# A change to a kernel

A Trainium2 kernel in raw Bass. Each change is traced through the code before it is run; then its result is given, and at the end why.

## The inputs

From the reference program:

~~~python
kernel_name = 'mk_xattn_ffn_d1_seqx_r8_0f091e'
~~~

The reference program's inputs, by name, type and shape:

~~~text
x: float32 [2, 512, 128]
ctx_1024: float32 [2, 77, 128]
mask_Bx1xSxS2_ik1: int32 [2, 1, 512, 77]
L0_xattn_Wv: float32 [8, 8]
L0_xattn_Wk: float32 [8, 8]
L0_xattn_Wq: float32 [8, 8]
L0_xattn_Wo: float32 [128, 128]
L0_xattn_bo: float32 [128]
L0_ffn_router_w: float32 [8, 128]
L0_ffn_w_fc: float32 [8, 512, 128]
L0_ffn_w_proj: float32 [8, 128, 512]
L0_ffn_shared_fc: float32 [512, 128]
L0_ffn_shared_proj: float32 [128, 512]
~~~

## The kernel

This version passes the check below. Parts that the changes do not touch are left out, as marked.

~~~python
from contextlib import ExitStack
import concourse.bass as bass
from concourse import mybir
F32 = mybir.dt.float32
F32R = mybir.dt.float32r
BF16 = mybir.dt.bfloat16
I32 = mybir.dt.int32
ALU = mybir.AluOpType
ACT = mybir.ActivationFunctionType
AX_X = mybir.AxisListType.X
P = 128
B, S, D = 2, 512, 128
NT = B * S // P
TB = S // P
H, HD = 16, 8
SK = 77
SKP = 80
UH = H // 2
JH = 4
NU = NT * 2
UPB = TB * 2
CH = UH * SKP // P
NE = 8
NN = NE + 1
FF = 512
FT = FF // P
BPN = B * FT
NB = NN * BPN
LAG = FT
TLAG = 3
PNR = 4
WARM = 4
EPS = 1e-5
MASKED = -1e20
SCALE = 1.0 / float(D) ** 0.5
SMALL = 3 * HD
def xattn_moe(nc, x, ctx_t, mask, small, wo_r, bo, w_all, out):
    ctx = ExitStack()
    with ctx:
        def sb(name, shape, dt):
            return ctx.enter_context(nc.sbuf_tensor(name, shape, dt))
        def sem(name):
            return ctx.enter_context(nc.semaphore(name))
        root_dram = nc.dram_tensor("root_dram", (NE, B * S), F32).ap()
        x_sb = sb("x_sb", [P, NT, D], F32)
        ctx_sb = sb("ctx_sb", [P, B * SK], F32)
        mask_sb = sb("mask_sb", [P, NT, SK], I32)
# ... lines 48 to 52 left out
        head_mask = sb("head_mask", [P, H], F32)
        warm = sb("warm", [P, 512], BF16)
        minus_half = sb("minus_half", [P, TB], F32)
        plus_half = sb("plus_half", [P, TB * NE], F32)
        prio = sb("prio", [P, NE], F32)
        stats = sb("stats", [P, 2, NT, 6], F32)
        mv = sb("mv", [P, 2, NT, 2], F32)
# ... lines 60 to 73 left out
        mask_bias = sb("mask_bias", [P, NT, SK], BF16)
# ... lines 75 to 94 left out
        comb = sb("comb", [P, B, TB, NE], F32)
        root = sb("root", [P, B, TB, NE], F32)
# ... lines 97 to 110 left out
        ps = ctx.enter_context(nc.psum_tensor("ps", [P, 8, 512], F32))
        PROB_BANK = (4, 5)
        Y_BANK = (4, 5)
        PV_BANK, MISC_BANK = 6, 7
        X_BANK = (6, 7, 4, 5)
        x_in = [sem("x_in0"), sem("x_in1")]
        ctx_in, mask_in, small_in, wo_in, bo_in = (sem(n) for n in (
            "ctx_in", "mask_in", "small_in", "wo_in", "bo_in"))
        w_in = [sem("w_in0"), sem("w_in1")]
        root_in = [[sem(f"root_in{q}{h}") for h in range(B)] for q in range(2)]
        root_out = [sem("root_out0"), sem("root_out1")]
# ... lines 122 to 125 left out
        bias_ready, xbo_ready, vblk_t_ready = sem("bias_ready"), sem("xbo_ready"), sem("vblk_t_ready")
# ... lines 127 to 138 left out
        logit_done, logit_read, rexp_done, comb_done, root_done, root_t_done, root_t_read = (
            sem(n) for n in ("logit_done", "logit_read", "rexp_done", "comb_done", "root_done",
                             "root_t_done", "root_t_read"))
        w_hi_done, w_lo_done = sem("w_hi_done"), sem("w_lo_done")
        xs_done, xs_hi_done, xs_lo_done = sem("xs_done"), sem("xs_hi_done"), sem("xs_lo_done")
        up_done, relu_done, square_done, hid_hi_done, hid_lo_done, down_done = (sem(n) for n in (
            "up_done", "relu_done", "square_done", "hid_hi_done", "hid_lo_done", "down_done"))
        y_read, y_t_done, y_ready = sem("y_read"), sem("y_t_done"), sem("y_ready")
        def at_least(eng, s, n):
            if not isinstance(n, int) or n > 0:
                eng.wait_ge(s, n)
        def heads_of(bank):
            return ps[:, bank, 0:JH * SK].rearrange("p (j k) -> p j k", k=SK)
        def slot_of(n):
            return (n + 1) % 2
        block = ctx.enter_context(nc.Block())
        @block.sync
        def _(sp):
            x_v = x.rearrange("(t p) d -> p t d", p=P)
            sp.dma_start(x_sb[:, 0:TB, :], x_v[:, 0:TB, :]).then_inc(x_in[0], 16)
            sp.dma_start(mask_sb[:, :, :], mask.rearrange("(t p) k -> p t k", p=P)).then_inc(mask_in, 16)
            sp.dma_start(x_sb[:, TB:NT, :], x_v[:, TB:NT, :]).then_inc(x_in[1], 16)
            sp.dma_start(wo_sb[:, :], wo_r).then_inc(wo_in, 16)
            sp.dma_start(bo_sb[:, :], bo.partition_broadcast(P)).then_inc(bo_in, 16)
            for n in range(2):
                sp.dma_start(w_raw[:, slot_of(n), :], w_all[n, :, :]).then_inc(w_in[slot_of(n)], 16)
            def load_w(n, slot):
                at_least(sp, w_lo_done, n - 1)
                sp.dma_start(w_raw[:, slot, :], w_all[n, :, :]).then_inc(w_in[slot], 16)
            def load_root(n, slot, h):
                at_least(sp, xs_done, 2 * (n - 1) + h - 3)
                sp.dma_start(root_b[:, slot, h, :],
                             root_dram[n - 1, h * S:(h + 1) * S].partition_broadcast(P))\
                  .then_inc(root_in[slot][h], 16)
            load_w(2, 1)
            for h in range(B):
                sp.wait_ge(root_t_read, h + 1)
                sp.dma_start(root_dram.rearrange("e (b t p) -> b t e p", b=B, t=TB)[h, :, :, :],
                             root_t[:, h, :]).then_inc(root_out[h], 16)
                sp.wait_ge(root_out[h], 16)
                load_root(1, 0, h)
                load_root(2, 1, h)
            for n in range(3, NN):
                load_w(n, slot_of(n))
                for h in range(B):
                    load_root(n, slot_of(n), h)
            out_v = out.rearrange("(t p) d -> p t d", p=P)
            for h in range(B):
                sp.wait_ge(y_ready, h + 1)
                sp.dma_start(out_v[:, h * TB:(h + 1) * TB, :], y_out[:, h * TB:(h + 1) * TB, :])\
                  .then_inc(out_done, 16)
            sp.wait_ge(out_done, 16 * B)
        @block.gpsimd
        def _(pool):
            steps = [0]
            def link(ins):
                steps[0] += 1
                ins.then_inc(pool_step, 1)
                pool.wait_ge(pool_step, steps[0])
# ... lines 198 to 206 left out
            def root_inverse(i, which, g):
                pool.wait_ge(var_ready, i + 1)
                pool.tensor_tensor(rstd[:, which, g * TB:(g + 1) * TB], var_eps[:, which, g * TB:(g + 1) * TB],
                                   minus_half[:, :], ALU.pow).then_inc(rstd_ready, 1)
            root_inverse(0, 0, 0)
            pool.wait_ge(ident_ready, 1)
            pool.tensor_copy(ident_bf[:, :], ident[:, :]).then_inc(ident_ready, 1)
            pool.wait_ge(mask_in, 16)
            pool.tensor_scalar(mask_bias[:, :, :], mask_sb[:, :, :], 0.0, MASKED, ALU.is_equal, ALU.mult)\
                .then_inc(bias_ready, 1)
            root_inverse(1, 0, 1)
            for i in range(NE):
                last = pool.memset(prio[:, i:i + 1], float(NE - i))
# ... lines 220 to 222 left out
            def normalise(k):
                pool.wait_ge(rec_done, k + 1)
                at_least(pool, pt_done, 2 * (k - PNR + 1))
                pool.tensor_tensor(prob_n[:, k % PNR, :, 0:SK], prob[:, k % 2, :, :],
                                   s_rec[:, k % 2, :].unsqueeze(2).broadcast_to([P, UH, SK]),
                                   ALU.mult).then_inc(norm_done, 1)
            def v_blocks(b):
                pool.wait_ge(kv_read, 2)
                pool.tensor_tensor(vblk_t[:, b, :, 0:SK], v_t[:, b, :].unsqueeze(1).broadcast_to([P, H, SK]),
                                   head_mask[:, :].unsqueeze(2).broadcast_to([P, H, SK]),
                                   ALU.mult).then_inc(vblk_t_ready, 1)
            def split_lo(n, slot):
                pool.wait_ge(w_hi_done, n + 1)
                pool.tensor_tensor(w_lo[:, slot, :], w_raw[:, slot, :], w_hi[:, slot, :].bitcast(F32),
                                   ALU.subtract).then_inc(w_lo_done, 1)
            def key_blocks_low(half):
                pool.wait_ge(kq_split, 2)
                heads = slice(half * UH, half * UH + UH)
                pool.tensor_tensor(kblk_lo[:, 1, heads, :],
                                   kq_lo[:, 1, :].bitcast(F32).unsqueeze(1).broadcast_to([P, UH, SK]),
                                   head_mask[:, heads].unsqueeze(2).broadcast_to([P, UH, SK]), ALU.mult)\
                    .then_inc(kblk_lo1_ready, 1)
            for k in range(NU):
                normalise(k)
                if k in (5, 6):
                    key_blocks_low(k - 5)
                if k in (0, 2):
                    v_blocks(k // 2)
                if k == 4:
                    pool.wait_ge(bo_in, 16)
                    pool.wait_ge(x_in[0], 16)
                    pool.wait_ge(x_in[1], 16)
                    pool.tensor_tensor(x_bo[:, :, :], x_sb[:, :, :],
                                       bo_sb[:, :].unsqueeze(1).broadcast_to([P, NT, D]), ALU.add)\
                        .then_inc(xbo_ready, 1)
                if k in (8, 10):
                    split_lo((k - 8) // 2, slot_of((k - 8) // 2))
                if k == 14:
                    root_inverse(2, 1, 0)
            pool.wait_ge(comb_done, 1)
            link(pool.memset(plus_half[:, :], 0.5))
            pool.tensor_tensor(root[:, 0, :, :].rearrange("p t e -> p (t e)"),
                               comb[:, 0, :, :].rearrange("p t e -> p (t e)"),
                               plus_half[:, :], ALU.pow).then_inc(root_done, 1)
            root_inverse(3, 1, 1)
            def scale_x(n, slot, turn, h):
                m = 2 * (n - 1) + h
                pool.wait_ge(root_in[slot][h], 16 * turn)
                at_least(pool, xs_lo_done, m - 1)
                pool.tensor_tensor(xs[:, h, :], xn2_t[:, h, :], root_b[:, slot, h, :], ALU.mult)\
                    .then_inc(xs_done, 1)
            scale_x(1, 0, 1, 0)
            scale_x(1, 0, 1, 1)
            for n in range(1, NN - 1):
                for h in range(B):
                    scale_x(n + 1, slot_of(n + 1), (n + 2) // 2, h)
                split_lo(n + 1, slot_of(n + 1))
        @block.scalar
        def _(act):
            act.dma_start(small_sb[:, :],
                          bass.AP(tensor=small.tensor, offset=0, ap=[[0, H], [SMALL, HD], [1, SMALL]]))\
                .then_inc(small_in, 16)
            act.dma_start(ctx_sb[:, :], ctx_t).then_inc(ctx_in, 16)
            act.wait_ge(kv_done, 1)
            act.activation(k_t[:, :], ps[:, PROB_BANK[0], 0:B * SK], ACT.Copy).then_inc(kv_read, 1)
            act.activation(v_t[:, :, :].rearrange("p b k -> p (b k)"),
# ... lines 289 to 293 left out
            def exps(k):
                act.wait_ge(sub_done, k + 1)
                at_least(act, norm_done, k - 1)
                act.activation(prob[:, k % 2, :, :], s_sub[:, k % 2, :, :], ACT.Exp, scale=SCALE)\
                    .then_inc(exp_done, 1)
            def read_transposed(k):
                b, half, qt = k // UPB, k % UPB // TB, k % TB
                if b > 0:
                    act.wait_ge(pv_half, half + 1)
                at = 0
                for i, cnt in enumerate((3, CH - 3)):
                    act.wait_ge(pt_done, 2 * k + i + 1)
                    act.activation(prob_t[:, half, at:at + cnt, qt * P:(qt + 1) * P],
                                   ps[:, PROB_BANK[i], 0:cnt * P].rearrange("p (c q) -> p c q", q=P),
                                   ACT.Copy).then_inc(pt_read, 1)
                    at += cnt
            def read_attn(b):
                act.wait_ge(pv_half, 2 * b + 2)
                if b > 0:
                    act.wait_ge(proj_o, b)
                act.activation(attn_t[:, :], ps[:, PV_BANK, :], ACT.Copy).then_inc(attn_read, 1)
            def read_xn2(b):
                act.wait_ge(xt2_done, TB * (b + 1))
                act.activation(xn2_t[:, b, :], ps[:, MISC_BANK, :], ACT.Copy).then_inc(xn2_read, 1)
            def split_hi(n, slot, turn):
                act.wait_ge(w_in[slot], 16 * turn)
                at_least(act, down_done, BPN * (n - 1))
                act.activation(w_hi[:, slot, :], w_raw[:, slot, :], ACT.Copy).then_inc(w_hi_done, 1)
            def router_exp(b):
                act.wait_ge(logit_read, b + 1)
                act.activation(r_exp[:, b, :, :], r_exp[:, b, :, :], ACT.Exp).then_inc(rexp_done, 1)
            for k in range(NU + TLAG):
                if k == 14:
                    read_attn(0)
                if k < NU:
                    exps(k)
# ... lines 330 to 339 left out
                    read_transposed(k - TLAG)
                if k in (8, 9):
                    split_hi(k - 8, slot_of(k - 8), 1)
                if k == 17:
                    read_xn2(0)
            def relu(n, h, f):
                i = BPN * n + FT * h + f
                act.wait_ge(up_done, i + 1)
                at_least(act, square_done, i - 1)
                act.activation(hid_r[:, f % 2, :], ps[:, f, :], ACT.Relu).then_inc(relu_done, 1)
            def square(n, h, f):
                i = BPN * n + FT * h + f
                act.wait_ge(relu_done, i + 1)
                at_least(act, hid_lo_done, i - 3)
                act.activation(hid[:, f, :], hid_r[:, f % 2, :], ACT.Square).then_inc(square_done, 1)
            def read_root(b):
                act.wait_ge(root_t_done, b + 1)
                act.activation(root_t[:, b, :], ps[0:TB * NE, MISC_BANK, 0:P], ACT.Copy).then_inc(root_t_read, 1)
            relu(0, 0, 0)
            router_exp(0)
            relu(0, 0, 1)
            square(0, 0, 0)
            square(0, 0, 1)
            read_attn(1)
            relu(0, 0, 2)
            square(0, 0, 2)
            relu(0, 0, 3)
            square(0, 0, 3)
            read_xn2(1)
            relu(0, 1, 0)
            router_exp(1)
            relu(0, 1, 1)
            square(0, 1, 0)
            read_root(0)
            relu(0, 1, 2)
            square(0, 1, 1)
            relu(0, 1, 3)
            square(0, 1, 2)
            for n in range(1, NN):
                for h in range(B):
                    for f in range(FT):
                        relu(n, h, f)
                        if f > 0:
                            square(n, h, f - 1)
                        elif h > 0:
                            square(n, h - 1, FT - 1)
                        else:
                            square(n - 1, B - 1, FT - 1)
                        if (h, f) == (0, 3) and n < NN - 1:
                            split_hi(n + 1, slot_of(n + 1), (n + 1) // 2 + 1)
                        if (n, h, f) == (1, 0, 1):
                            act.wait_ge(comb_done, 2)
                            act.activation(root[:, 1, :, :], comb[:, 1, :, :], ACT.Sqrt).then_inc(root_done, 1)
                        if (n, h, f) == (1, 0, 2):
                            read_root(1)
            square(NN - 1, B - 1, FT - 1)
            for h in range(B):
                act.wait_ge(down_done, NB if h else NB - FT)
                act.activation(y_t[:, h, :], ps[:, Y_BANK[h], :], ACT.Copy).then_inc(y_read, 1)
        @block.vector
        def _(dve):
            steps = [0]
            def link(ins):
                steps[0] += 1
                ins.then_inc(dve_step, 1)
                dve.wait_ge(dve_step, steps[0])
            def layer_norm_stats(which, src, g):
                for t in range(g * TB, (g + 1) * TB):
                    last = dve.bn_stats(stats[:, which, t, :], src[:, t, :])
                link(last)
                for t in range(g * TB, (g + 1) * TB):
                    last = dve.bn_aggr(mv[:, which, t, :], stats[:, which, t, :])
                link(last)
                dve.tensor_scalar(var_eps[:, which, g * TB:(g + 1) * TB], mv[:, which, g * TB:(g + 1) * TB, 1],
                                  EPS, None, ALU.add).then_inc(var_ready, 1)
            def layer_norm_apply(i, which, src, dst, g):
                dve.wait_ge(rstd_ready, i + 1)
                for t in range(g * TB, (g + 1) * TB):
                    dve.tensor_scalar(dst[:, t, :], src[:, t, :], mv[:, which, t, 0:1],
                                      rstd[:, which, t:t + 1], ALU.subtract, ALU.mult).then_inc(xn_ready, 1)
# ... lines 420 to 462 left out
            def probs_sum(k):
                dve.wait_ge(exp_done, k + 1)
                dve.tensor_reduce(s_sum[:, k % 2, :], prob[:, k % 2, :, :], AX_X, ALU.add).then_inc(sum_done, 1)
            def probs_rec(k):
                dve.wait_ge(sum_done, k + 1)
                at_least(dve, norm_done, k - 1)
                dve.reciprocal(s_rec[:, k % 2, :], s_sum[:, k % 2, :]).then_inc(rec_done, 1)
            def residual(b):
                dve.wait_ge(proj_o, b + 1)
                dve.wait_ge(xbo_ready, 1)
                dve.tensor_tensor(x2[:, b * TB:(b + 1) * TB, :],
                                  ps[:, MISC_BANK, :].rearrange("p (t d) -> p t d", d=D),
                                  x_bo[:, b * TB:(b + 1) * TB, :], ALU.add).then_inc(x2_done, 1)
                dve.wait_ge(x2_done, b + 1)
            def split_x2(b):
                dve.wait_ge(xn2_read, b + 1)
                dve.tensor_copy(x2_hi[:, b, :], xn2_t[:, b, :]).then_inc(x2_hi_done, 1)
                dve.wait_ge(x2_hi_done, b + 1)
                dve.tensor_tensor(x2_lo[:, b, :], xn2_t[:, b, :], x2_hi[:, b, :].bitcast(F32), ALU.subtract)\
                    .then_inc(x2_lo_done, 1)
            for k in range(NU + 1):
# ... lines 484 to 503 left out
                    dve.wait_ge(xn_hi_done, TB + 1)
                    dve.tensor_tensor(xn_lo[:, 1, :], ps[:, PV_BANK, :], xn_hi[:, 1, :].bitcast(F32),
                                      ALU.subtract).then_inc(xn_lo_done, 1)
                if k == 15:
                    residual(0)
                    layer_norm_stats(1, x2, 0)
                if k == 16:
                    layer_norm_apply(2, 1, x2, xn2, 0)
            split_x2(0)
            def router_sub(b):
                dve.wait_ge(logit_done, b + 1)
                logits = ps[:, (MISC_BANK, PV_BANK)[b], 0:TB * NE].rearrange("p (t e) -> p t e", e=NE)
                link(dve.tensor_reduce(r_s[:, 0, :], logits, AX_X, ALU.max))
                dve.tensor_tensor(r_exp[:, b, :, :], logits,
                                  r_s[:, 0, :].unsqueeze(2).broadcast_to([P, TB, NE]), ALU.subtract)\
                    .then_inc(logit_read, 1)
            def over_experts(a):
                return a.unsqueeze(2).broadcast_to([P, TB, NE])
            def router_top2(b):
                dve.wait_ge(rexp_done, b + 1)
                order = prio[:, :].unsqueeze(1).broadcast_to([P, TB, NE])
                link(dve.tensor_reduce(r_s[:, 0, :], r_exp[:, b, :, :], AX_X, ALU.add))
                link(dve.reciprocal(r_s[:, 1, :], r_s[:, 0, :]))
                link(dve.tensor_tensor(r_p[:, :, :], r_exp[:, b, :, :], over_experts(r_s[:, 1, :]), ALU.mult))
                link(dve.tensor_reduce(r_s[:, 2, :], r_p[:, :, :], AX_X, ALU.max))
                link(dve.tensor_tensor(r_a[:, :, :], r_p[:, :, :], over_experts(r_s[:, 2, :]), ALU.is_equal))
                link(dve.tensor_tensor(r_a[:, :, :], r_a[:, :, :], order, ALU.mult))
                link(dve.tensor_reduce(r_s[:, 3, :], r_a[:, :, :], AX_X, ALU.max))
                link(dve.tensor_tensor(r_b[:, :, :], r_a[:, :, :], over_experts(r_s[:, 3, :]), ALU.is_equal))
                link(dve.scalar_tensor_tensor(r_a[:, :, :], r_b[:, :, :], -2.0, r_p[:, :, :], ALU.mult, ALU.add))
                link(dve.tensor_reduce(r_s[:, 4, :], r_a[:, :, :], AX_X, ALU.max))
                link(dve.tensor_tensor(r_a[:, :, :], r_a[:, :, :], over_experts(r_s[:, 4, :]), ALU.is_equal))
                link(dve.tensor_tensor(r_a[:, :, :], r_a[:, :, :], order, ALU.mult))
                link(dve.tensor_reduce(r_s[:, 5, :], r_a[:, :, :], AX_X, ALU.max))
                link(dve.tensor_tensor(r_a[:, :, :], r_a[:, :, :], over_experts(r_s[:, 5, :]), ALU.is_equal))
                link(dve.tensor_tensor(r_s[:, 6, :], r_s[:, 2, :], r_s[:, 4, :], ALU.add))
                link(dve.tensor_scalar(r_s[:, 6, :], r_s[:, 6, :], 1e-9, None, ALU.max))
                link(dve.reciprocal(r_s[:, 7, :], r_s[:, 6, :]))
                link(dve.tensor_tensor(r_a[:, :, :], r_a[:, :, :], r_b[:, :, :], ALU.add))
                link(dve.tensor_tensor(r_c[:, :, :], r_p[:, :, :], over_experts(r_s[:, 7, :]), ALU.mult))
                dve.tensor_tensor(comb[:, b, :, :], r_c[:, :, :], r_a[:, :, :], ALU.mult).then_inc(comb_done, 1)
            def hid_high(n, h, f):
                i = BPN * n + FT * h + f
                dve.wait_ge(square_done, i + 1)
                at_least(dve, down_done, i - 3)
                dve.tensor_copy(hid_hi[:, f, :], hid[:, f, :]).then_inc(hid_hi_done, 1)
            def hid_low(n, h, f):
                i = BPN * n + FT * h + f
                dve.wait_ge(hid_hi_done, i + 1)
                dve.tensor_tensor(hid_lo[:, f, :], hid[:, f, :], hid_hi[:, f, :].bitcast(F32),
                                  ALU.subtract).then_inc(hid_lo_done, 1)
            def split_xs(n, h):
                m = 2 * (n - 1) + h
                dve.wait_ge(xs_done, m + 1)
                if not isinstance(n, int) or n > 1:
                    dve.wait_ge(up_done, FT * (2 * n + h - 1))
                dve.tensor_copy(xs_hi[:, h, :], xs[:, h, :]).then_inc(xs_hi_done, 1)
                dve.wait_ge(xs_hi_done, m + 1)
                dve.tensor_tensor(xs_lo[:, h, :], xs[:, h, :], xs_hi[:, h, :].bitcast(F32), ALU.subtract)\
                    .then_inc(xs_lo_done, 1)
            dve.wait_ge(const_ready, 1)
            router_sub(0)
            router_top2(0)
            hid_high(0, 0, 0)
            hid_high(0, 0, 1)
            hid_low(0, 0, 0)
            hid_low(0, 0, 1)
            residual(1)
            layer_norm_stats(1, x2, 1)
            hid_high(0, 0, 2)
            layer_norm_apply(3, 1, x2, xn2, 1)
            hid_low(0, 0, 2)
            hid_high(0, 0, 3)
            hid_low(0, 0, 3)
            split_x2(1)
            router_sub(1)
            hid_high(0, 1, 0)
            router_top2(1)
            hid_high(0, 1, 1)
            hid_low(0, 1, 0)
            split_xs(1, 0)
            hid_high(0, 1, 2)
            hid_low(0, 1, 1)
            hid_high(0, 1, 3)
            hid_low(0, 1, 2)
            for n in range(1, NN):
                for h in range(B):
                    for f in range(FT):
                        hid_high(n, h, f)
                        if f > 0:
                            hid_low(n, h, f - 1)
                        elif h > 0:
                            hid_low(n, h - 1, FT - 1)
                        else:
                            hid_low(n - 1, B - 1, FT - 1)
                        if (n, h, f) == (1, 0, 1):
                            split_xs(1, 1)
                        if f == FT - 1 and n < NN - 1:
                            split_xs(n + 1, h)
            hid_low(NN - 1, B - 1, FT - 1)
            for h in range(B):
                dve.wait_ge(y_t_done, h + 1)
# ... lines 606 to 609 left out
        def _(pe):
            def three(out_ap, w, wl, m, ml, start, stop):
                pe.matmul(out_ap, lhsT=w, rhs=m, start=start, stop=False)
                pe.matmul(out_ap, lhsT=w, rhs=ml, start=False, stop=False)
                return pe.matmul(out_ap, lhsT=wl, rhs=m, start=False, stop=stop)
# ... lines 615 to 619 left out
            def bd_of(i):
                return bd[:, i, :, :].rearrange("p h e -> p (h e)")
# ... lines 622 to 627 left out
            def transpose_x(i, src, g, bank, done):
                for t in range(TB):
                    pe.wait_ge(xn_ready, TB * i + t + 1)
                    pe.transpose(ps[:, bank, t * P:(t + 1) * P], src[:, g * TB + t, :], ident[:, :])\
                        .then_inc(done, 1)
# ... lines 633 to 642 left out
            def scores(k):
                b, half, qt = k // UPB, k % UPB // TB, k % TB
                if k < TB:
                    pe.wait_ge(xn_lo_done, k + 1)
                if b == 0 and qt == 0:
                    pe.wait_ge(kblk_hi_ready, half + 1)
                    pe.wait_ge(kblk_lo_ready, half + 1)
                if b > 0 and qt == 0:
                    pe.wait_ge(kblk_hi_ready, 2 + half + 1)
                    pe.wait_ge(kblk_lo1_ready, half + 1)
                if k == UPB:
                    pe.wait_ge(xn_lo_done, TB + 1)
                at_least(pe, sub_done, k - 1)
                for i in range(2):
                    g = 2 * half + i
                    dst = heads_of(2 * (k % 2) + i)
                    q = slice(qt * P, (qt + 1) * P)
                    pe.matmul(dst, lhsT=ident_bf[:, :],
                              rhs=mask_bias[:, b * TB + qt, :].unsqueeze(1).broadcast_to([P, JH, SK]),
                              start=True, stop=False)
                    heads = slice(g * JH, (g + 1) * JH)
                    last = three(dst, xn_hi[:, b, q], xn_lo[:, b, q],
                                 kblk_hi[:, b, heads, :], kblk_lo[:, b, heads, :], False, True)
                last.then_inc(score_done, 1)
# ... lines 667 to 677 left out
            def pv(b, c):
                half = c // CH
                if c % CH == 0:
                    pe.wait_ge(pt_read, 2 * (UPB * b + TB * (half + 1)))
                    pe.wait_ge(vblk_ready, 5)
                    if b > 0 and c == 0:
                        pe.wait_ge(attn_read, b)
                ins = pe.matmul(ps[:, PV_BANK, :], lhsT=vblk[:, b * 2 * CH + c, :],
                                rhs=prob_t[:, half, c % CH, :], start=(c == 0), stop=(c == 2 * CH - 1))
                if c % CH == CH - 1:
                    ins.then_inc(pv_half, 1)
            def project_out(b):
                pe.wait_ge(attn_read, b + 1)
                if b == 0:
                    pe.wait_ge(wo_in, 16)
                    pe.wait_ge(vblk_ready, 5)
                else:
                    pe.wait_ge(logit_read, b)
                for t in range(TB):
                    last = pe.matmul(ps[:, MISC_BANK, t * P:(t + 1) * P], lhsT=attn_t[:, t * P:(t + 1) * P],
                                     rhs=wo_sb[:, 0:D], start=True, stop=True)
                last.then_inc(proj_o, 1)
            pv_at = {7: (0, (0, 1)), 8: (0, (2, 3)), 9: (0, (4,)), 11: (0, (5, 6)), 12: (0, (7, 8)), 13: (0, (9,)),
                     15: (1, (0, 1)), 16: (1, (2, 3)), 17: (1, (4,))}
            for k in range(NU + TLAG):
                if k < NU:
                    scores(k)
# ... lines 705 to 728 left out
                        pv(b, c)
                if k == 15:
                    project_out(0)
                if k == 17:
                    pe.wait_ge(x2_done, 1)
                    transpose_x(2, xn2, 0, MISC_BANK, xt2_done)
            def logits(b):
                pe.wait_ge(xn2_read, b + 1)
                if b == 1:
                    pe.wait_ge(attn_read, 2)
                for t in range(TB):
                    last = pe.matmul(ps[:, (MISC_BANK, PV_BANK)[b], t * NE:(t + 1) * NE], lhsT=xn2_t[:, b, t * P:(t + 1) * P],
                                     rhs=wo_sb[:, D:D + NE], start=True, stop=True)
                last.then_inc(logit_done, 1)
            def transpose_root(b):
                pe.wait_ge(root_done, b + 1)
                if b == 0:
                    pe.wait_ge(xn2_read, 2)
                else:
                    pe.wait_ge(root_t_read, b)
                pe.transpose(ps[0:TB * NE, MISC_BANK, 0:P], root[:, b, :, :].rearrange("p t e -> p (t e)"),
                             ident[:, :]).then_inc(root_t_done, 1)
            def up(n, slot, h, f):
                i = BPN * n + FT * h + f
                first = isinstance(n, int) and n == 0
                if isinstance(i, int) and i < FT:
                    pe.wait_ge(sub_done, NU - 1 + f // 2)
                at_least(pe, relu_done, i - 3)
                if h == 0 and f == 0:
                    pe.wait_ge(w_lo_done, n + 1)
                if f == 0:
                    if first:
                        pe.wait_ge(x2_lo_done, h + 1)
                    else:
                        pe.wait_ge(xs_lo_done, 2 * (n - 1) + h + 1)
                hi, lo = (x2_hi, x2_lo) if first else (xs_hi, xs_lo)
                w = slice(f * P, (f + 1) * P)
                three(ps[:, f, :], w_hi[:, slot, w], w_lo[:, slot, w], hi[:, h, :], lo[:, h, :], True, True)\
                    .then_inc(up_done, 1)
            def down(n, slot, h, f):
                i = BPN * n + FT * h + f
                if isinstance(i, int) and i == 0:
                    pe.wait_ge(pt_read, 2 * NU)
                pe.wait_ge(hid_lo_done, i + 1)
                w = slice(FF + f * P, FF + (f + 1) * P)
                three(ps[:, Y_BANK[h], :], w_hi[:, slot, w], w_lo[:, slot, w], hid_hi[:, f, :], hid_lo[:, f, :],
                      isinstance(n, int) and n == 0 and f == 0, isinstance(n, int) and n == NN - 1 and f == FT - 1)\
                    .then_inc(down_done, 1)
# ... lines 777 to 779 left out
            for c in range(CH, 2 * CH):
                pv(1, c)
            up(0, 1, 0, 2)
            project_out(1)
            up(0, 1, 0, 3)
            down(0, 1, 0, 0)
            down(0, 1, 0, 1)
            pe.wait_ge(x2_done, 2)
            transpose_x(3, xn2, 1, MISC_BANK, xt2_done)
            down(0, 1, 0, 2)
            logits(1)
            down(0, 1, 0, 3)
            up(0, 1, 1, 0)
            up(0, 1, 1, 1)
            transpose_root(0)
            up(0, 1, 1, 2)
            up(0, 1, 1, 3)
            for n in range(1, NN):
                slot = slot_of(n)
                for h in range(B):
                    for f in range(FT):
                        up(n, slot, h, f)
                        if h > 0:
                            down(n, slot, h - 1, f)
                        else:
                            down(n - 1, 1 - slot, B - 1, f)
                        if (n, h, f) == (1, 0, 1):
                            transpose_root(1)
            for f in range(FT):
                down(NN - 1, slot_of(NN - 1), 1, f)
            for h in range(B):
# ... lines 811 to 815 left out
def kernel(x, ctx_1024, mask_Bx1xSxS2_ik1, L0_xattn_Wv, L0_xattn_Wk, L0_xattn_Wq, L0_xattn_Wo, L0_xattn_bo,
# ... lines 817 to 820 left out
    up = np.concatenate([np.asarray(L0_ffn_shared_fc)[None], np.asarray(L0_ffn_w_fc)]).transpose(0, 2, 1)
    down = np.concatenate([np.asarray(L0_ffn_shared_proj)[None], np.asarray(L0_ffn_w_proj)])
    down = down.reshape(NN, D, FT, P).transpose(0, 3, 2, 1).reshape(NN, P, FF)
# ... lines 824 to 835 left out
    for name, a in arrays.items():
        arrays[name] = a = np.ascontiguousarray(a)
        args.append(nc.dram_tensor(name, a.shape, mybir.dt.from_np(a.dtype), kind="ExternalInput").ap())
    args.append(nc.dram_tensor("out", (B * S, D), F32, kind="ExternalOutput").ap())
# ... lines 840 to 843 left out
~~~

## The check

Each version is built for the chip and then run in the instruction-level simulator with its race detector on. The run must end, and the outputs must be finite and agree with the reference within bounds. A version can fail by a data race, a semaphore race, a deadlock, NaN or inf, wrong values, a read of memory that it has not written, or a refusal by the build. The simulator fills memory that was never written with NaN and refuses most reads of bytes that still belong to an earlier tile.

## Change 1, to the kernel above

~~~diff
--- before.py
+++ after.py
@@ -29,7 +29,7 @@
 LAG = FT
 TLAG = 3
 PNR = 4
-WARM = 4
+WARM = 9
 EPS = 1e-5
 MASKED = -1e20
 SCALE = 1.0 / float(D) ** 0.5
@@ -53,7 +53,6 @@
         head_mask = sb("head_mask", [P, H], F32)
         warm = sb("warm", [P, 512], BF16)
         minus_half = sb("minus_half", [P, TB], F32)
-        plus_half = sb("plus_half", [P, TB * NE], F32)
         prio = sb("prio", [P, NE], F32)
         stats = sb("stats", [P, 2, NT, 6], F32)
         mv = sb("mv", [P, 2, NT, 2], F32)
@@ -114,8 +113,8 @@
         PV_BANK, MISC_BANK = 6, 7
         X_BANK = (6, 7, 4, 5)
         x_in = [sem("x_in0"), sem("x_in1")]
-        ctx_in, mask_in, small_in, wo_in, bo_in = (sem(n) for n in (
-            "ctx_in", "mask_in", "small_in", "wo_in", "bo_in"))
+        mask_in = [sem("mask_in0"), sem("mask_in1")]
+        ctx_in, small_in, wo_in, bo_in = (sem(n) for n in ("ctx_in", "small_in", "wo_in", "bo_in"))
         w_in = [sem("w_in0"), sem("w_in1")]
         root_in = [[sem(f"root_in{q}{h}") for h in range(B)] for q in range(2)]
         root_out = [sem("root_out0"), sem("root_out1")]
@@ -151,12 +150,22 @@
             return ps[:, bank, 0:JH * SK].rearrange("p (j k) -> p j k", k=SK)
         def slot_of(n):
             return (n + 1) % 2
+        def block_of(n, h, f):
+            if isinstance(n, int) and n < 2:
+                return FT * (2 * h + n) + f
+            return FT * (2 * n + h) + f
+        FIRST_UNITS = [(0, 0), (1, 0), (0, 1), (1, 1)]
+        UNITS = FIRST_UNITS + [(n, h) for n in range(2, NN) for h in range(B)]
         block = ctx.enter_context(nc.Block())
         @block.sync
         def _(sp):
             x_v = x.rearrange("(t p) d -> p t d", p=P)
             sp.dma_start(x_sb[:, 0:TB, :], x_v[:, 0:TB, :]).then_inc(x_in[0], 16)
-            sp.dma_start(mask_sb[:, :, :], mask.rearrange("(t p) k -> p t k", p=P)).then_inc(mask_in, 16)
+            sp.dma_start(ctx_sb[:, :], ctx_t).then_inc(ctx_in, 16)
+            mask_v = mask.rearrange("(t p) k -> p t k", p=P)
+            for b in range(B):
+                sp.dma_start(mask_sb[:, b * TB:(b + 1) * TB, :], mask_v[:, b * TB:(b + 1) * TB, :])\
+                  .then_inc(mask_in[b], 16)
             sp.dma_start(x_sb[:, TB:NT, :], x_v[:, TB:NT, :]).then_inc(x_in[1], 16)
             sp.dma_start(wo_sb[:, :], wo_r).then_inc(wo_in, 16)
             sp.dma_start(bo_sb[:, :], bo.partition_broadcast(P)).then_inc(bo_in, 16)
@@ -208,12 +217,14 @@
                 pool.wait_ge(var_ready, i + 1)
                 pool.tensor_tensor(rstd[:, which, g * TB:(g + 1) * TB], var_eps[:, which, g * TB:(g + 1) * TB],
                                    minus_half[:, :], ALU.pow).then_inc(rstd_ready, 1)
-            root_inverse(0, 0, 0)
+            def mask_to_bias(b):
+                pool.wait_ge(mask_in[b], 16)
+                pool.tensor_scalar(mask_bias[:, b * TB:(b + 1) * TB, :], mask_sb[:, b * TB:(b + 1) * TB, :],
+                                   0.0, MASKED, ALU.is_equal, ALU.mult).then_inc(bias_ready, 1)
             pool.wait_ge(ident_ready, 1)
             pool.tensor_copy(ident_bf[:, :], ident[:, :]).then_inc(ident_ready, 1)
-            pool.wait_ge(mask_in, 16)
-            pool.tensor_scalar(mask_bias[:, :, :], mask_sb[:, :, :], 0.0, MASKED, ALU.is_equal, ALU.mult)\
-                .then_inc(bias_ready, 1)
+            root_inverse(0, 0, 0)
+            mask_to_bias(0)
             root_inverse(1, 0, 1)
             for i in range(NE):
                 last = pool.memset(prio[:, i:i + 1], float(NE - i))
@@ -244,11 +255,13 @@
                     .then_inc(kblk_lo1_ready, 1)
             for k in range(NU):
                 normalise(k)
+                if k == 4:
+                    mask_to_bias(1)
                 if k in (5, 6):
                     key_blocks_low(k - 5)
                 if k in (0, 2):
                     v_blocks(k // 2)
-                if k == 4:
+                if k == 7:
                     pool.wait_ge(bo_in, 16)
                     pool.wait_ge(x_in[0], 16)
                     pool.wait_ge(x_in[1], 16)
@@ -257,13 +270,8 @@
                         .then_inc(xbo_ready, 1)
                 if k in (8, 10):
                     split_lo((k - 8) // 2, slot_of((k - 8) // 2))
-                if k == 14:
+                if k == 15:
                     root_inverse(2, 1, 0)
-            pool.wait_ge(comb_done, 1)
-            link(pool.memset(plus_half[:, :], 0.5))
-            pool.tensor_tensor(root[:, 0, :, :].rearrange("p t e -> p (t e)"),
-                               comb[:, 0, :, :].rearrange("p t e -> p (t e)"),
-                               plus_half[:, :], ALU.pow).then_inc(root_done, 1)
             root_inverse(3, 1, 1)
             def scale_x(n, slot, turn, h):
                 m = 2 * (n - 1) + h
@@ -271,8 +279,8 @@
                 at_least(pool, xs_lo_done, m - 1)
                 pool.tensor_tensor(xs[:, h, :], xn2_t[:, h, :], root_b[:, slot, h, :], ALU.mult)\
                     .then_inc(xs_done, 1)
-            scale_x(1, 0, 1, 0)
-            scale_x(1, 0, 1, 1)
+            for h in range(B):
+                scale_x(1, 0, 1, h)
             for n in range(1, NN - 1):
                 for h in range(B):
                     scale_x(n + 1, slot_of(n + 1), (n + 2) // 2, h)
@@ -282,7 +290,6 @@
             act.dma_start(small_sb[:, :],
                           bass.AP(tensor=small.tensor, offset=0, ap=[[0, H], [SMALL, HD], [1, SMALL]]))\
                 .then_inc(small_in, 16)
-            act.dma_start(ctx_sb[:, :], ctx_t).then_inc(ctx_in, 16)
             act.wait_ge(kv_done, 1)
             act.activation(k_t[:, :], ps[:, PROB_BANK[0], 0:B * SK], ACT.Copy).then_inc(kv_read, 1)
             act.activation(v_t[:, :, :].rearrange("p b k -> p (b k)"),
@@ -317,13 +324,13 @@
                 act.activation(xn2_t[:, b, :], ps[:, MISC_BANK, :], ACT.Copy).then_inc(xn2_read, 1)
             def split_hi(n, slot, turn):
                 act.wait_ge(w_in[slot], 16 * turn)
-                at_least(act, down_done, BPN * (n - 1))
+                at_least(act, down_done, block_of(n - 2, B - 1, FT) if n >= 2 else 0)
                 act.activation(w_hi[:, slot, :], w_raw[:, slot, :], ACT.Copy).then_inc(w_hi_done, 1)
             def router_exp(b):
                 act.wait_ge(logit_read, b + 1)
                 act.activation(r_exp[:, b, :, :], r_exp[:, b, :, :], ACT.Exp).then_inc(rexp_done, 1)
             for k in range(NU + TLAG):
-                if k == 14:
+                if k == 15:
                     read_attn(0)
                 if k < NU:
                     exps(k)
@@ -340,58 +347,55 @@
                     read_transposed(k - TLAG)
                 if k in (8, 9):
                     split_hi(k - 8, slot_of(k - 8), 1)
-                if k == 17:
+                if k == 18:
                     read_xn2(0)
             def relu(n, h, f):
-                i = BPN * n + FT * h + f
+                i = block_of(n, h, f)
                 act.wait_ge(up_done, i + 1)
                 at_least(act, square_done, i - 1)
                 act.activation(hid_r[:, f % 2, :], ps[:, f, :], ACT.Relu).then_inc(relu_done, 1)
             def square(n, h, f):
-                i = BPN * n + FT * h + f
+                i = block_of(n, h, f)
                 act.wait_ge(relu_done, i + 1)
                 at_least(act, hid_lo_done, i - 3)
                 act.activation(hid[:, f, :], hid_r[:, f % 2, :], ACT.Square).then_inc(square_done, 1)
             def read_root(b):
                 act.wait_ge(root_t_done, b + 1)
                 act.activation(root_t[:, b, :], ps[0:TB * NE, MISC_BANK, 0:P], ACT.Copy).then_inc(root_t_read, 1)
+            def root_of_weight(b):
+                act.wait_ge(comb_done, b + 1)
+                act.activation(root[:, b, :, :], comb[:, b, :, :], ACT.Sqrt).then_inc(root_done, 1)
+            router_exp(0)
             relu(0, 0, 0)
-            router_exp(0)
             relu(0, 0, 1)
             square(0, 0, 0)
             square(0, 0, 1)
+            root_of_weight(0)
             read_attn(1)
+            read_root(0)
             relu(0, 0, 2)
             square(0, 0, 2)
             relu(0, 0, 3)
             square(0, 0, 3)
             read_xn2(1)
-            relu(0, 1, 0)
             router_exp(1)
-            relu(0, 1, 1)
-            square(0, 1, 0)
-            read_root(0)
-            relu(0, 1, 2)
-            square(0, 1, 1)
-            relu(0, 1, 3)
-            square(0, 1, 2)
-            for n in range(1, NN):
-                for h in range(B):
-                    for f in range(FT):
-                        relu(n, h, f)
-                        if f > 0:
-                            square(n, h, f - 1)
-                        elif h > 0:
-                            square(n, h - 1, FT - 1)
-                        else:
-                            square(n - 1, B - 1, FT - 1)
-                        if (h, f) == (0, 3) and n < NN - 1:
-                            split_hi(n + 1, slot_of(n + 1), (n + 1) // 2 + 1)
-                        if (n, h, f) == (1, 0, 1):
-                            act.wait_ge(comb_done, 2)
-                            act.activation(root[:, 1, :, :], comb[:, 1, :, :], ACT.Sqrt).then_inc(root_done, 1)
-                        if (n, h, f) == (1, 0, 2):
-                            read_root(1)
+            for u, (n, h) in enumerate(UNITS):
+                if u == 0:
+                    continue
+                for f in range(FT):
+                    relu(n, h, f)
+                    if f > 0:
+                        square(n, h, f - 1)
+                    elif u > 1:
+                        square(*UNITS[u - 1], FT - 1)
+                    if (u, f) == (2, 0):
+                        root_of_weight(1)
+                    if (u, f) == (2, 1):
+                        read_root(1)
+                    if (n, h, f) == (1, 1, 3):
+                        split_hi(2, slot_of(2), 2)
+                    if (h, f) == (0, 3) and 1 < n < NN - 1:
+                        split_hi(n + 1, slot_of(n + 1), (n + 1) // 2 + 1)
             square(NN - 1, B - 1, FT - 1)
             for h in range(B):
                 act.wait_ge(down_done, NB if h else NB - FT)
@@ -504,10 +508,9 @@
                     dve.wait_ge(xn_hi_done, TB + 1)
                     dve.tensor_tensor(xn_lo[:, 1, :], ps[:, PV_BANK, :], xn_hi[:, 1, :].bitcast(F32),
                                       ALU.subtract).then_inc(xn_lo_done, 1)
-                if k == 15:
+                if k == 16:
                     residual(0)
                     layer_norm_stats(1, x2, 0)
-                if k == 16:
                     layer_norm_apply(2, 1, x2, xn2, 0)
             split_x2(0)
             def router_sub(b):
@@ -519,9 +522,9 @@
                     .then_inc(logit_read, 1)
             def over_experts(a):
                 return a.unsqueeze(2).broadcast_to([P, TB, NE])
-            def router_top2(b):
+            order = prio[:, :].unsqueeze(1).broadcast_to([P, TB, NE])
+            def router_first(b):
                 dve.wait_ge(rexp_done, b + 1)
-                order = prio[:, :].unsqueeze(1).broadcast_to([P, TB, NE])
                 link(dve.tensor_reduce(r_s[:, 0, :], r_exp[:, b, :, :], AX_X, ALU.add))
                 link(dve.reciprocal(r_s[:, 1, :], r_s[:, 0, :]))
                 link(dve.tensor_tensor(r_p[:, :, :], r_exp[:, b, :, :], over_experts(r_s[:, 1, :]), ALU.mult))
@@ -530,12 +533,14 @@
                 link(dve.tensor_tensor(r_a[:, :, :], r_a[:, :, :], order, ALU.mult))
                 link(dve.tensor_reduce(r_s[:, 3, :], r_a[:, :, :], AX_X, ALU.max))
                 link(dve.tensor_tensor(r_b[:, :, :], r_a[:, :, :], over_experts(r_s[:, 3, :]), ALU.is_equal))
+            def router_second(b):
                 link(dve.scalar_tensor_tensor(r_a[:, :, :], r_b[:, :, :], -2.0, r_p[:, :, :], ALU.mult, ALU.add))
                 link(dve.tensor_reduce(r_s[:, 4, :], r_a[:, :, :], AX_X, ALU.max))
                 link(dve.tensor_tensor(r_a[:, :, :], r_a[:, :, :], over_experts(r_s[:, 4, :]), ALU.is_equal))
                 link(dve.tensor_tensor(r_a[:, :, :], r_a[:, :, :], order, ALU.mult))
                 link(dve.tensor_reduce(r_s[:, 5, :], r_a[:, :, :], AX_X, ALU.max))
                 link(dve.tensor_tensor(r_a[:, :, :], r_a[:, :, :], over_experts(r_s[:, 5, :]), ALU.is_equal))
+            def router_weight(b):
                 link(dve.tensor_tensor(r_s[:, 6, :], r_s[:, 2, :], r_s[:, 4, :], ALU.add))
                 link(dve.tensor_scalar(r_s[:, 6, :], r_s[:, 6, :], 1e-9, None, ALU.max))
                 link(dve.reciprocal(r_s[:, 7, :], r_s[:, 6, :]))
@@ -543,12 +548,12 @@
                 link(dve.tensor_tensor(r_c[:, :, :], r_p[:, :, :], over_experts(r_s[:, 7, :]), ALU.mult))
                 dve.tensor_tensor(comb[:, b, :, :], r_c[:, :, :], r_a[:, :, :], ALU.mult).then_inc(comb_done, 1)
             def hid_high(n, h, f):
-                i = BPN * n + FT * h + f
+                i = block_of(n, h, f)
                 dve.wait_ge(square_done, i + 1)
                 at_least(dve, down_done, i - 3)
                 dve.tensor_copy(hid_hi[:, f, :], hid[:, f, :]).then_inc(hid_hi_done, 1)
             def hid_low(n, h, f):
-                i = BPN * n + FT * h + f
+                i = block_of(n, h, f)
                 dve.wait_ge(hid_hi_done, i + 1)
                 dve.tensor_tensor(hid_lo[:, f, :], hid[:, f, :], hid_hi[:, f, :].bitcast(F32),
                                   ALU.subtract).then_inc(hid_lo_done, 1)
@@ -563,7 +568,9 @@
                     .then_inc(xs_lo_done, 1)
             dve.wait_ge(const_ready, 1)
             router_sub(0)
-            router_top2(0)
+            router_first(0)
+            router_second(0)
+            router_weight(0)
             hid_high(0, 0, 0)
             hid_high(0, 0, 1)
             hid_low(0, 0, 0)
@@ -571,35 +578,32 @@
             residual(1)
             layer_norm_stats(1, x2, 1)
             hid_high(0, 0, 2)
+            hid_low(0, 0, 2)
             layer_norm_apply(3, 1, x2, xn2, 1)
-            hid_low(0, 0, 2)
             hid_high(0, 0, 3)
+            split_xs(1, 0)
             hid_low(0, 0, 3)
             split_x2(1)
             router_sub(1)
-            hid_high(0, 1, 0)
-            router_top2(1)
-            hid_high(0, 1, 1)
-            hid_low(0, 1, 0)
-            split_xs(1, 0)
-            hid_high(0, 1, 2)
-            hid_low(0, 1, 1)
-            hid_high(0, 1, 3)
-            hid_low(0, 1, 2)
-            for n in range(1, NN):
-                for h in range(B):
-                    for f in range(FT):
-                        hid_high(n, h, f)
-                        if f > 0:
-                            hid_low(n, h, f - 1)
-                        elif h > 0:
-                            hid_low(n, h - 1, FT - 1)
-                        else:
-                            hid_low(n - 1, B - 1, FT - 1)
-                        if (n, h, f) == (1, 0, 1):
-                            split_xs(1, 1)
-                        if f == FT - 1 and n < NN - 1:
-                            split_xs(n + 1, h)
+            for u, (n, h) in enumerate(UNITS):
+                if u == 0:
+                    continue
+                for f in range(FT):
+                    hid_high(n, h, f)
+                    if f > 0:
+                        hid_low(n, h, f - 1)
+                    elif u > 1:
+                        hid_low(*UNITS[u - 1], FT - 1)
+                    if u == 1:
+                        (router_first, router_second, router_weight, lambda b: None)[f](1)
+                    if (u, f) == (2, FT - 2):
+                        split_xs(1, 1)
+                    if (u, f) == (3, 1):
+                        split_xs(2, 0)
+                    if (u, f) == (3, FT - 1):
+                        split_xs(2, 1)
+                    if n > 1 and f == FT - 1 and n < NN - 1:
+                        split_xs(n + 1, h)
             hid_low(NN - 1, B - 1, FT - 1)
             for h in range(B):
                 dve.wait_ge(y_t_done, h + 1)
@@ -648,6 +652,7 @@
                     pe.wait_ge(kblk_hi_ready, half + 1)
                     pe.wait_ge(kblk_lo_ready, half + 1)
                 if b > 0 and qt == 0:
+                    pe.wait_ge(bias_ready, 2)
                     pe.wait_ge(kblk_hi_ready, 2 + half + 1)
                     pe.wait_ge(kblk_lo1_ready, half + 1)
                 if k == UPB:
@@ -692,13 +697,14 @@
                     pe.wait_ge(wo_in, 16)
                     pe.wait_ge(vblk_ready, 5)
                 else:
-                    pe.wait_ge(logit_read, b)
+                    pe.wait_ge(root_t_read, b)
                 for t in range(TB):
                     last = pe.matmul(ps[:, MISC_BANK, t * P:(t + 1) * P], lhsT=attn_t[:, t * P:(t + 1) * P],
                                      rhs=wo_sb[:, 0:D], start=True, stop=True)
                 last.then_inc(proj_o, 1)
-            pv_at = {7: (0, (0, 1)), 8: (0, (2, 3)), 9: (0, (4,)), 11: (0, (5, 6)), 12: (0, (7, 8)), 13: (0, (9,)),
-                     15: (1, (0, 1)), 16: (1, (2, 3)), 17: (1, (4,))}
+            pv_at = {7: (0, (0, 1)), 8: (0, (2,)), 9: (0, (3,)), 10: (0, (4,)),
+                     11: (0, (5, 6)), 12: (0, (7,)), 13: (0, (8,)), 14: (0, (9,)),
+                     15: (1, (0, 1)), 16: (1, (2,)), 17: (1, (3,)), 18: (1, (4,))}
             for k in range(NU + TLAG):
                 if k < NU:
                     scores(k)
@@ -729,7 +735,7 @@
                         pv(b, c)
                 if k == 15:
                     project_out(0)
-                if k == 17:
+                if k == 18:
                     pe.wait_ge(x2_done, 1)
                     transpose_x(2, xn2, 0, MISC_BANK, xt2_done)
             def logits(b):
@@ -742,14 +748,13 @@
                 last.then_inc(logit_done, 1)
             def transpose_root(b):
                 pe.wait_ge(root_done, b + 1)
-                if b == 0:
+                if b == 1:
                     pe.wait_ge(xn2_read, 2)
-                else:
-                    pe.wait_ge(root_t_read, b)
+                pe.wait_ge(logit_read, b + 1)
                 pe.transpose(ps[0:TB * NE, MISC_BANK, 0:P], root[:, b, :, :].rearrange("p t e -> p (t e)"),
                              ident[:, :]).then_inc(root_t_done, 1)
             def up(n, slot, h, f):
-                i = BPN * n + FT * h + f
+                i = block_of(n, h, f)
                 first = isinstance(n, int) and n == 0
                 if isinstance(i, int) and i < FT:
                     pe.wait_ge(sub_done, NU - 1 + f // 2)
@@ -766,7 +771,7 @@
                 three(ps[:, f, :], w_hi[:, slot, w], w_lo[:, slot, w], hi[:, h, :], lo[:, h, :], True, True)\
                     .then_inc(up_done, 1)
             def down(n, slot, h, f):
-                i = BPN * n + FT * h + f
+                i = block_of(n, h, f)
                 if isinstance(i, int) and i == 0:
                     pe.wait_ge(pt_read, 2 * NU)
                 pe.wait_ge(hid_lo_done, i + 1)
@@ -780,31 +785,25 @@
             for c in range(CH, 2 * CH):
                 pv(1, c)
             up(0, 1, 0, 2)
+            transpose_root(0)
             project_out(1)
             up(0, 1, 0, 3)
-            down(0, 1, 0, 0)
-            down(0, 1, 0, 1)
+            for f in range(3):
+                down(0, 1, 0, f)
             pe.wait_ge(x2_done, 2)
             transpose_x(3, xn2, 1, MISC_BANK, xt2_done)
-            down(0, 1, 0, 2)
+            down(0, 1, 0, 3)
             logits(1)
-            down(0, 1, 0, 3)
-            up(0, 1, 1, 0)
-            up(0, 1, 1, 1)
-            transpose_root(0)
-            up(0, 1, 1, 2)
-            up(0, 1, 1, 3)
-            for n in range(1, NN):
-                slot = slot_of(n)
-                for h in range(B):
-                    for f in range(FT):
-                        up(n, slot, h, f)
-                        if h > 0:
-                            down(n, slot, h - 1, f)
-                        else:
-                            down(n - 1, 1 - slot, B - 1, f)
-                        if (n, h, f) == (1, 0, 1):
-                            transpose_root(1)
+            for u, (n, h) in enumerate(UNITS):
+                if u == 0:
+                    continue
+                for f in range(FT):
+                    up(n, slot_of(n), h, f)
+                    if u > 1:
+                        m, g = UNITS[u - 1]
+                        down(m, slot_of(m), g, f)
+                    if (u, f) == (2, 1):
+                        transpose_root(1)
             for f in range(FT):
                 down(NN - 1, slot_of(NN - 1), 1, f)
             for h in range(B):
~~~

### Trace

1. Hunks in order.
- `WARM` goes from 4 to 9; `plus_half` is removed.
- `mask_in` becomes two semaphores. `block_of`, `FIRST_UNITS` and `UNITS` appear. SP gains the `ctx_sb` load, and the mask load is split per b.
- Pool: ident copy before `root_inverse(0,0,0)`, `mask_to_bias(b)`, xbo at k=7, `root_inverse(2,1,0)` at k=15, pow for `root[:,0]` removed.
- ACT: ctx load removed, `split_hi` threshold, `read_attn(0)` at 15, `read_xn2(0)` at 18, `root_of_weight`, loop over `UNITS`.
- DVE: residual, stats and apply all at k=16, router cut in three, `split_xs` moved, loop over `UNITS`.
- PE: `bias_ready` 2, `project_out(1)` waits on `root_t_read`, `pv_at`, `transpose_x(2)` at 18, `transpose_root` waits, loop over `UNITS`.

2. Numbering. `block_of`: (0,0) gives 0..3, (1,0) gives 4..7, (0,1) gives 8..11, (1,1) gives 12..15, (2,0) gives 16..19, (8,1) gives 68..71. `UNITS` has the same order, so counts and issue order agree on PE, ACT and DVE. PE `down` runs (0,0) before the loop, (1,0) in u=2, (0,1) in u=3, (1,1) in u=4: also block order.

3. Ring buffers. `hid_r` is guarded by `square_done` i-1, `hid` by `hid_lo_done` i-3, `hid_hi` and `hid_lo` by `down_done` i-3, bank f by `relu_done` i-3. All depend only on consecutive blocks cycling f, which holds at the joints 3→4, 7→8, 11→12 and 15→16.

4. Are the weight slots overwritten early? `split_hi(2)` rewrites slot 1, last used by (0,1), blocks 8..11. The threshold is `block_of(0,1,4)` = 12. For n=3 it is 16, ending (1,1); for n=4, `block_of(2,1,4)` = 24. `split_lo` follows through `w_hi_done`. `split_hi(2)` stands at (1,1,3) on ACT; PE issues `down(0,1,3)` in u=3 f=3 after `up(1,1,3)`, whose `relu_done` need is 12. `hid_low(0,1,3)` is in u=3 f=0 on DVE. It ends. The others stand at (n,0,3), n=2..7, giving 3..8, each once.

5. Y banks: `down(0,1,0,0)` starts bank 4; (1,0) adds to it; `down(0,1,1,0)` at block 8 starts bank 5 before (1,1) adds. The Trainium skill says a first matmul clears the bits of its own 2 KiB bank only, so bank 4's open sum survives the start in bank 5. The last copies wait for 68 and 72, which still match.

6. MISC bank around batch 1. `logits(0)` is read by `router_sub(0)`, and `transpose_root(0)` waits `logit_read` 1. `project_out(1)` waits `root_t_read` 1, after `read_root(0)`. `transpose_x(3)` waits `x2_done` 2. `transpose_root(1)` waits `xn2_read` 2 and `logit_read` 2. Every rewrite follows the read of the previous content. `logits(1)` goes to PV after `attn_read` 2.

7. Can that chain block itself? ACT: `router_exp(0)` needs `logits(0)` and `router_sub(0)`; the exact place of `logits(0)` is left out, but neither it nor the first `up` calls wait on an ACT step after the loop. Then relu 0,1, square 0,1 (no DVE need), `root_of_weight(0)` on `comb_done` 1, `read_attn(1)` on `pv_half` 4, `read_root(0)`. PE meanwhile issues `pv(1,5..9)`, `up(0,1,0,2)`, `transpose_root(0)`, and then waits in `project_out(1)` for `root_t_read` 1. DVE gives comb before `hid_high(0,0,0)`, so nothing closes a ring.

8. DVE then: `residual(1)` on `proj_o` 2, stats (`var_ready` 4), hid 2, `layer_norm_apply(3)` on Pool's `root_inverse(3)`, `hid_high(0,0,3)`, `split_xs(1,0)` on `xs_done` 1. The last comes from Pool's `scale_x(1,0,1,0)`, fed by SP's root load after `root_t_read` 1, with `load_w(2,1)` needing only `w_lo_done` 1. PE's `down(0,0,3)` waits `hid_lo_done` 4, after `split_xs(1,0)`; `logits(1)` follows; `router_sub(1)` comes later on DVE than both. `transpose_x(3)` precedes `down(0,0,3)`, so `split_x2(1)` is fed.

9. Units 1 to 3. u=1: `up(1,0,0)` needs `xs_lo_done` 1 and `w_lo_done` 2. DVE's `router_first(1)` needs `rexp_done` 2, issued before ACT's u=1. comb(1) is made in u=1 f=2; ACT takes it at (2,0), PE transposes at (2,1), and ACT `read_root(1)` comes at (2,1) after `square(0,1,0)`. DVE `split_xs(1,1)` at (2,2) follows `hid_high(0,1,2)`, needing `square_done` 11; ACT reaches that without DVE's later steps, since it needs `hid_lo_done` 7. `up(1,1,0)` waits `xs_lo_done` 2.

10. `split_xs(2,0)` at (3,1) waits `up_done` 12, though xs_hi[0] was last read by blocks 4..7; safe, and block 11 is in u=2. `split_xs(2,1)` at (3,3) waits 16, exactly blocks 12..15, and `hid_high(1,1,3)` has already required them. `split_xs(3,0)` waits 20 after (2,0,3). Pool's xs rewrites need `xs_lo_done` m-1: for m=2 it is 1, for m=3 it is 2, in the order DVE makes them.

11. Attention lag. `pv(0,4)` moves to PE 10; ACT's `read_transposed(8)`, iteration 11, waits `pv_half` 1. `pv(0,9)` moves to 14; `read_attn(0)` at ACT 15 waits `pv_half` 2, and PE 15's `pv(1,0)` waits `attn_read` 1. ACT 14 needs only PE 14. `pv(1,4)` at 18 is inside range(19). Does the DVE wait at k=16 hang on Pool's k=15? Pool needs `rec_done` 16; the printed block is the end of the last loop pass, so the reciprocals precede it. `normalise(15)` needs `pt_done` 24, PE 14. Then `var_ready` 3 comes before the apply. ACT 18 waits `xt2_done` 4 after `read_transposed(15)`, which PE 18 supplies.

12. Mask. `mask_to_bias(0)` fills tiles 0..3 and `(1)` tiles 4..7. `scores(8)` is the first reader of tile 4 and waits `bias_ready` 2. Pool produces it after `normalise(4)`, which needs no scores as late as `scores(8)`. The wait for batch 0's bias is in lines left out; count 1 now covers tiles 0..3, all that k<8 reads. Each half has its own DMA semaphore, so completions cannot mix.

13. New operands and names: Sqrt of `comb[:,0]` is the form used for batch 1, SBUF to SBUF on ACT; comb is nonnegative. `plus_half` had one printed use, removed. `ctx_in` keeps its name on SP, an HWDGE queue. `r_a`, `r_b`, `r_p`, `r_s` across the three router parts are written by no hid step, and `link` waits remain after each part except the final comb, which signals.

14. Pool waits `ident_ready` before `root_inverse(0)`; its producer is in lines left out, as is the loop that uses `WARM`. The printed lines show no fault in either.

15. Weighing: the riskiest new access is `transpose_root(0)` and `project_out(1)` in the MISC bank, closed by `pe.wait_ge(logit_read, b + 1)` and `pe.wait_ge(root_t_read, b)`. The reordered FFN counts agree through `block_of`. No race, deadlock or wrong index was found, so a pass is forecast, with the remaining doubt in the lines left out.

Verdict before the run: it passes the check (chance of passing: 87 in 100).

### Result

The version passed the check.

## Why change 1 passed

A near version deadlocked:

~~~text
DeadlockException: Deadlock detected!
simulate(): machine quiescent with 42 timeline(s) still parked — deadlock:
  core 0 I-1302: parked on SemWait { wait: SyncWait { sync_type: semaphore, id: 173, ant_name: Some("square_done"), wait_mode: sem_ge_imm, wait_value: Some(12), wait_reg: None }, receive_overhead_ns: 11 }
  core 0 I-2208: parked on SemWait { wait: SyncWait { sync_type: semaphore, id: 170, ant_name: Some("xs_lo_done"), wait_mode: sem_ge_imm, wait_value: Some(2), wait_reg: None }, receive_overhead_ns: 29 }
[cut]
~~~

From that version to this one:

~~~diff
--- before.py
+++ after.py
@@ -597,5 +597,5 @@
                     if u == 1:
                         (router_first, router_second, router_weight, lambda b: None)[f](1)
-                    if (u, f) == (2, FT - 1):
+                    if (u, f) == (2, FT - 2):
                         split_xs(1, 1)
                     if (u, f) == (3, 1):
~~~

The fragile place is where unit (1, 1) gets its split input. `up(1, 1, 0)` waits for `xs_lo_done` 2, which only `split_xs(1, 1)` supplies on DVE. ACT issues `square(0, 1, 3)`, the twelfth square, after `relu(1, 1, 0)`, which waits for `up_done` 13, that is, for `up(1, 1, 0)`. So `split_xs(1, 1)` must not stand behind anything that needs `square_done` 12.

`if (u, f) == (2, FT - 2):` keeps that. At (2, 2), `hid_high(0, 1, 2)` has needed only `square_done` 11, and `square(0, 1, 2)` is issued before `relu(1, 1, 0)`.

The near version used `FT - 1`. There `hid_high(0, 1, 3)` comes first on DVE and waits for `square_done` 12. The ring is DVE to ACT's square, to PE's `up(1, 1, 0)`, and back to DVE's split. The message shows both values: `square_done` 12 on I-1302, likely `hid_high(0, 1, 3)`, and `xs_lo_done` 2 on I-2208, likely `up(1, 1, 0)`. Pool's `scale_x(2, ...)` for h = 1 also waits for `xs_lo_done` 2, and the message does not name engines. The rule, that a wait blocks later instructions of its in-order queue, fits the code and the message.

The trace in hindsight. The forecast was right. Step 9 decided it: it places `split_xs(1,1)` after `hid_high(0,1,2)`, with `square_done` 11, and notes that `up(1,1,0)` waits `xs_lo_done` 2. It does not write out the ring that one trip later would close, and step 15 ranks the MISC bank as riskiest instead. Steps 7, 11 and 14 rested partly on left-out lines: the place of `logits(0)`, the transposes and reciprocals, and the producer of `ident_ready`. The pass settles those doubts for the simulator only; a chip run is not run.

To carry over. When a software pipeline delays one stage across a unit boundary, check that the producer of the next unit's input does not stand behind a wait that only that next unit's first step can release.
